# A change to a kernel

A Trainium2 kernel in Tile for eight cores. Each change is traced through the code before it is run; then its result is given, and at the end why.

## The inputs

From the reference program:

~~~python
kernel_name = 'mk_conv_preact_d1_conv_nchw128_fff1d3'
_drawn_inputs = setup_float32
def setup_float32(seed: int = 0):
    np.random.seed(seed)
    _w = jnp.asarray
    def _rec_inputs():
        import jax
        import jax.numpy as jnp
        _gk = jax.random.key(0)
        x = -0.0003972 + 0.9999 * jax.random.normal(jax.random.fold_in(_gk, 1), (64, 128, 64, 25), jnp.float32)
        return x
    x = _rec_inputs()
    def _L0_conv_setup():
        import jax, jax.numpy as jnp
        import numpy as np
        N_HEAD = 8
        key = jax.random.key(0)
        ks = jax.random.split(key, 5)
        N, C, T, V = (64, 128, 64, 25)
        x = jax.random.normal(ks[0], (N, C, T, V), dtype=jnp.float32)
        Wa = jax.random.normal(ks[1], (C, C), dtype=jnp.float32) * (1.0 / np.sqrt(C))
        ba = jax.random.normal(ks[2], (C,), dtype=jnp.float32) * 0.01
        Wp = jax.random.normal(ks[3], (C, C), dtype=jnp.float32) * (1.0 / np.sqrt(C))
        bp = jax.random.normal(ks[4], (C,), dtype=jnp.float32) * 0.01
        temp = jnp.ones((N_HEAD, 1), dtype=jnp.float32)
        denom_bias = jnp.zeros((N_HEAD, 1, 1), dtype=jnp.float32)
        return {'x': x, 'Wa': Wa, 'ba': ba, 'Wp': Wp, 'bp': bp, 'temp': temp, 'denom_bias': denom_bias}
    _L0_conv_all = _L0_conv_setup()
    _L0_conv_in = {k: v for k, v in _L0_conv_all.items() if k in ('Wa', 'ba', 'Wp', 'bp', 'temp', 'denom_bias', )}
    del _L0_conv_all
    return {
        "x": x,
        "L0_conv_Wa": _L0_conv_in["Wa"],
        "L0_conv_ba": _L0_conv_in["ba"],
        "L0_conv_Wp": _L0_conv_in["Wp"],
        "L0_conv_bp": _L0_conv_in["bp"],
        "L0_conv_temp": _L0_conv_in["temp"],
        "L0_conv_denom_bias": _L0_conv_in["denom_bias"],
    }
def setup_float32(seed=0):
    import zlib
    import numpy as np
    out = dict(_drawn_inputs(seed))
    spreads = {'L0_conv_temp': (1.0, 0.6), 'L0_conv_denom_bias': (0.0, 2.0)}
    factors = {'L0_conv_Wa': 25.622, 'L0_conv_ba': 200.0, 'L0_conv_Wp': 25.876, 'L0_conv_bp': 8.0}
    for name, (base, spread) in spreads.items():
        noise = np.random.default_rng([zlib.crc32(name.encode()), seed]).standard_normal(out[name].shape)
        drawn = base * np.exp(spread * noise) if base else spread * noise
        out[name] = jnp.asarray(drawn.astype(out[name].dtype))
    for name, factor in factors.items():
        out[name] = (out[name] * factor).astype(out[name].dtype)
    return out
def setup_inputs():
    return {k: jnp.asarray(v).astype(jnp.bfloat16) for k, v in setup_float32(0).items()}
~~~

## The kernel

This version passes the check below.

~~~python
import numpy as np
import ml_dtypes
from concourse import mybir, bass
from concourse.libnrt import PhysicalAddress, get_dma_mask_from_physical, logical_to_physical_core_id
BF = mybir.dt.bfloat16
F32 = mybir.dt.float32
F16 = mybir.dt.float16
A = mybir.AluOpType
AF = mybir.ActivationFunctionType
AX = mybir.AxisListType.X
EPS_DEN = 1e-8
NB = 13
T = 1600
HALF = [(0, 7), (7, 13)]
LO = [0, 896]
LEN = [896, 704]
RING = 4
P = 9.5
W0, W1, T0, TOT1, C0, C1, SM0, TOT2, D0, D1, O0, X0 = 4, 1.5, 6, 9.5, 10.5, 1.5, 14, 21, 22.5, 1.5, 26, 30
def input_shard_spec():
    return {"x": (("core_a", "core_b", "hbm"), None, None, None)}
def blk_tokens(b):
    return (1472, 1600) if b == 12 else (128 * b, 128 * b + 128)
def const_bf16():
    i = np.arange(128)
    eye = np.eye(128)
    tri = (i[:, None] <= i[None, :]).astype(np.float32)
    late = (i[:, None] >= 64).astype(np.float32)
    head = (i[:, None] // 16 == np.arange(8)[None, :]).astype(np.float32)
    oneh = np.zeros((128, 12, 12))
    for b in range(12):
        oneh[:, b, b] = 1
    cols = [eye, tri, tri * late, np.ones((128, 128)), np.ones((128, 128)) * late, head, oneh.reshape(128, 144)]
    return np.concatenate(cols, axis=1).astype(ml_dtypes.bfloat16)
def const_carry():
    cm = np.zeros((44, T), np.float32)
    t = np.arange(T)
    for k in range(12):
        cm[k] = cm[32 + k] = t >= 128 * (k + 1)
    return cm.astype(ml_dtypes.bfloat16)
def const_select():
    m = np.zeros((NB, 8, NB, 8, 16), np.float32)
    for b in range(NB):
        for h in range(8):
            m[b, h, b, h] = -1.0
    return m.reshape(104, NB * 128).astype(np.float16)
def const_f32():
    i = np.arange(128)
    eye = np.eye(128)
    avg = (i[:, None] // 4 == i[None, :] // 4) * 0.25
    return np.concatenate([eye, avg, np.ones((128, 128))], axis=1).astype(np.float32)
def kernel(tc, ins, outs):
    nc = tc.nc
    ctx = nc.allow_low_precision(reason="bf16 operands of fp32 accumulations")
    with ctx:
        _kernel(tc, nc, ins, outs)
def _kernel(tc, nc, ins, outs):
    V, S, G, PE = nc.vector, nc.scalar, nc.gpsimd, nc.tensor
    xv = ins["x"].rearrange("n c t v -> n c (t v)")
    ov = outs[0].rearrange("n c t v -> n c (t v)")
    cb_d = nc.inline_tensor(const_bf16(), name="cb_d")
    sel_d = nc.inline_tensor(const_select(), name="sel_d")
    cc_d = nc.inline_tensor(const_carry(), name="cc_d")
    cf_d = nc.inline_tensor(const_f32(), name="cf_d")
    with tc.sbuf_pool(name="const", bufs=1) as cp, \
            tc.sbuf_pool(name="land", bufs=1) as lp, \
            tc.sbuf_pool(name="work", bufs=2) as wp, \
            tc.psum_pool(name="big", bufs=3) as bigp, \
            tc.psum_pool(name="sm", bufs=2) as smp:
        S.preload_act_table_set("natural_log_exp_and_others")
        xs = [cp.tile([128, T], BF, name=f"x{s}") for s in range(8)]
        land = [lp.tile([128, 7, T], BF, name=f"land{k}") for k in range(RING)]
        cb = cp.tile([128, 5 * 128 + 152], BF, name="cb")
        cf = cp.tile([128, 384], F32, name="cf")
        cm = cp.tile([44, T], BF, name="cm")
        sel = cp.tile([104, NB, 128], F16, name="sel")
        wa_n = cp.tile([128, 128], BF, name="wa_n")
        wp_n = cp.tile([128, 128], BF, name="wp_n")
        vec = cp.tile([128, 2], BF, name="vec")
        tmpb = cp.tile([128, 8], BF, name="tmpb")
        nc.sync.dma_start(out=xs[0][:], in_=xv[0])
        nc.scalar.dma_start(out=cf[:], in_=cf_d[:])
        nc.scalar.dma_start(out=cb[:], in_=cb_d[:])
        nc.sync.dma_start(out=wa_n[:], in_=ins["L0_conv_Wa"][:, :])
        nc.sync.dma_start(out=wp_n[:], in_=ins["L0_conv_Wp"][:, :])
        nc.sync.dma_start(out=vec[:, 0:1], in_=ins["L0_conv_ba"][:].unsqueeze(1))
        nc.sync.dma_start(out=vec[:, 1:2], in_=ins["L0_conv_bp"][:].unsqueeze(1))
        nc.sync.dma_start(out=tmpb[:], in_=ins["L0_conv_temp"][:, :].rearrange("h o -> o h").to_broadcast([128, 8]))
        nc.scalar.dma_start(out=cm[:], in_=cc_d[:])
        nc.scalar.dma_start(out=sel[:], in_=sel_d[:].rearrange("k (b c) -> k b c", c=128))
        for s in range(1, 8):
            nc.sync.dma_start(out=xs[s][:], in_=xv[s])
        eye, tri, tri12, ones, ones64 = (cb[:, 128 * k:128 * k + 128] for k in range(5))
        oneh = cb[:, 648:792]
        eyef, avgf, onesf = (cf[:, 128 * k:128 * k + 128] for k in range(3))
        waT = cp.tile([128, 128], BF, name="waT")
        wpT = cp.tile([128, 128], BF, name="wpT")
        tb = cp.tile([128, 8], BF, name="tb")
        bias = cp.tile([128, 2], F32, name="bias")
        t0 = smp.tile([128, 1024], BF, name="T", tag="s")
        PE.transpose(t0[:, 0:128], wa_n[:], eye)
        PE.transpose(t0[:, 128:256], wp_n[:], eye)
        V.tensor_copy(out=waT[:], in_=t0[:, 0:128])
        V.tensor_scalar(out=wpT[:], in0=t0[:, 128:256], scalar1=-1.0, scalar2=None, op0=A.mult)
        V.tensor_tensor(out=tb[:], in0=tmpb[:], in1=cb[:, 640:648], op=A.mult)
        V.tensor_copy(out=bias[:, 1:2], in_=vec[:, 1:2])
        s0 = smp.tile([128, 512], F32, name="sm", tag="s")
        PE.matmul(s0[:, 0:1], lhsT=waT[:], rhs=vec[:, 1:2], start=True, stop=True)
        V.tensor_tensor(out=bias[:, 0:1], in0=vec[:, 0:1], in1=s0[:, 0:1], op=A.subtract)
        crs = [cp.tile([44, 128], BF, name=f"cr{k}") for k in range(4)]
        for c in crs:
            V.memset(c[:], 0.0)
        def norm(s):
            st = wp.tile([128, 4, 6], F32, name="st")
            mv = wp.tile([128, 2], F32, name="mv")
            for k in range(4):
                V.bn_stats(out=st[:, k], in_=xs[s][:, 400 * k:400 * k + 400])
            V.bn_aggr(out=mv[:], in_=st[:])
            V.scalar_tensor_tensor(out=mv[:, 1:2], in0=mv[:, 0:1], scalar=mv[:, 0:1], in1=mv[:, 1:2],
                                   op0=A.mult, op1=A.add)
            p = smp.tile([128, 512], F32, name="sm", tag="s")
            PE.matmul(p[:, 0:2], lhsT=avgf, rhs=mv[:], start=True, stop=True)
            g = wp.tile([128, 4], F32, name="g")
            V.tensor_copy(out=g[:, 0:2], in_=p[:, 0:2])
            V.scalar_tensor_tensor(out=g[:, 2:3], in0=g[:, 0:1], scalar=g[:, 0:1], in1=g[:, 1:2],
                                   op0=A.mult, op1=A.subtract)
            S.activation(out=g[:, 3:4], in_=g[:, 2:3], func=AF.Ln, scale=-1.0, bias=epsb[:])
            r = wp.tile([128, 2], F32, name="r")
            S.activation(out=r[:, 0:1], in_=g[:, 3:4], func=AF.Exp, scale=-0.5)
            V.scalar_tensor_tensor(out=r[:, 1:2], in0=g[:, 0:1], scalar=r[:, 0:1], in1=bias[:, 1:2],
                                   op0=A.mult, op1=A.subtract, reverse1=True)
            xn = wp.tile([128, T], BF, name="xn", bufs=4)
            eng = V if s == 0 else G
            eng.tensor_scalar(out=xn[:], in0=xs[s][:], scalar1=r[:, 0:1], scalar2=r[:, 1:2], op0=A.mult, op1=A.add)
            return xn
        epsb = cp.tile([128, 1], F32, name="epsb")
        V.memset(epsb[:], 1e-5)
        tinyb = cp.tile([128, 1], F32, name="tinyb")
        V.memset(tinyb[:], 1e-18)
        def totals(stat, cr):
            p = smp.tile([128, 512], F32, name="tot", tag="s")
            for b in range(12):
                PE.matmul(p[0:12, 0:128], lhsT=oneh[:, 12 * b:12 * b + 12], rhs=stat[:, b], start=b == 0, stop=b == 11)
            V.tensor_copy(out=cr[0:12, :], in_=p[0:12, 0:128])
            V.tensor_tensor(out=cr[32:44, :], in0=p[0:12, 0:128], in1=cr[0:12, :], op=A.subtract)
        def cumsum(stat, cr, h):
            b0, b1 = HALF[h]
            p = bigp.tile([128, 1024], F32, name="big")
            for b in range(b0, b1):
                c0 = 128 * (b - b0)
                w = 64 if b == 12 else 128
                m = tri12[:, 64:128] if b == 12 else tri
                PE.matmul(p[:, c0:c0 + w], lhsT=stat[:, b], rhs=m, start=c0 % 512 == 0, stop=False,
                          skip_group_check=True)
            for c0 in range(0, LEN[h], 512):
                w = min(512, LEN[h] - c0)
                PE.matmul(p[:, c0:c0 + w], lhsT=cr[:], rhs=cm[:, LO[h] + c0:LO[h] + c0 + w],
                          start=False, stop=True, skip_group_check=True)
            return p
        def sample(s):
            xn = norm(s)
            w = wp.tile([128, T], BF, name="w", bufs=4)
            sq = wp.tile([128, T], BF, name="sq", bufs=3)
            sqT = wp.tile([128, NB, 128], BF, name="sqT")
            for h in range(2):
                yield W0 + h * W1
                p = bigp.tile([128, 1024], F32, name="big")
                for c0 in range(0, LEN[h], 512):
                    n = min(512, LEN[h] - c0)
                    PE.matmul(p[:, c0:c0 + n], lhsT=waT[:], rhs=xn[:, LO[h] + c0:LO[h] + c0 + n], start=True, stop=True)
                sl = slice(LO[h], LO[h] + LEN[h])
                S.activation(out=w[:, sl], in_=p[:, 0:LEN[h]], func=AF.Identity, bias=bias[:, 0:1])
                eng = V if s == 0 else G
                eng.tensor_tensor(out=sq[:, sl], in0=w[:, sl], in1=w[:, sl], op=A.mult)
                yield T0 + h * W1
                tp = smp.tile([128, 1024], BF, name="T", tag="s")
                b0, b1 = HALF[h]
                for b in range(b0, b1):
                    a, z = blk_tokens(b)
                    PE.transpose(tp[:, 128 * (b - b0):128 * (b - b0) + 128], sq[:, a:z], eye)
                V.tensor_copy(out=sqT[:, b0:b1], in_=tp[:, 0:128 * (b1 - b0)].rearrange("p (b c) -> p b c", c=128))
            yield TOT1
            totals(sqT, crs[2 * (s % 2)])
            ratio = wp.tile([128, T], BF, name="ratio")
            for h in range(2):
                sl = slice(LO[h], LO[h] + LEN[h])
                yield C0 + h * C1
                p = cumsum(sqT, crs[2 * (s % 2)], h)
                l = wp.tile([128, 896], F32, name="l")
                S.activation(out=l[:, 0:LEN[h]], in_=p[:, 0:LEN[h]], func=AF.Ln, bias=tinyb[:])
                S.activation(out=ratio[:, sl], in_=l[:, 0:LEN[h]], func=AF.Exp, scale=-1.0)
                V.tensor_scalar(out=ratio[:, sl], in0=ratio[:, sl], scalar1=1e12, scalar2=None, op0=A.min)
                V.tensor_tensor(out=ratio[:, sl], in0=ratio[:, sl], in1=sq[:, sl], op=A.mult)
            sq1 = wp.tile([128, NB, 128], BF, name="sq1", bufs=3)
            V.tensor_scalar(out=sq1[:], in0=sqT[:], scalar1=1.0, scalar2=None, op0=A.add)
            yield SM0
            p = smp.tile([128, 512], F32, name="sm", tag="s")
            for b in range(NB):
                a, z = blk_tokens(b)
                PE.matmul(p[:, 8 * b:8 * b + 8], lhsT=ratio[:, a:z], rhs=tb[:], start=True, stop=True)
            tv = p[:, 0:104].rearrange("p (b h) -> p b h", h=8)
            mx = wp.tile([128, 8], F32, name="mx")
            V.tensor_reduce(out=mx[:], in_=p[:, 0:104].rearrange("p (b h) -> p h b", h=8), axis=AX, op=A.max)
            PE.transpose(p[0:8, 224:352], mx[:], eyef)
            m8 = wp.tile([8, 1], F32, name="m8")
            V.tensor_reduce(out=m8[:], in_=p[0:8, 224:352], axis=AX, op=A.max)
            dg = wp.tile([8, 8], F32, name="dg")
            V.tensor_scalar(out=dg[:], in0=eyef[0:8, 0:8], scalar1=m8[:], scalar2=None, op0=A.mult)
            PE.matmul(p[:, 352:360], lhsT=onesf[0:8, :], rhs=dg[:], start=True, stop=True)
            V.tensor_copy(out=mx[:], in_=p[:, 352:360])
            q = wp.tile([128, NB, 8], F32, name="q")
            V.tensor_tensor(out=q[:], in0=tv, in1=mx[:].unsqueeze(1).to_broadcast([128, NB, 8]), op=A.subtract)
            e = wp.tile([128, NB, 8], BF, name="e")
            S.activation(out=e[:], in_=q[:], func=AF.Exp)
            c = p[:, 112:224].rearrange("p (b h) -> p b h", h=8)
            PE.matmul(c[:, 0:12], lhsT=tri, rhs=e[:, 0:12], start=True, stop=False, skip_group_check=True)
            PE.matmul(c[:, 12], lhsT=tri12, rhs=e[:, 12], start=False, stop=False, skip_group_check=True)
            PE.matmul(c[:, 13], lhsT=ones64, rhs=e[:, 12], start=False, stop=False, skip_group_check=True)
            for b in range(12):
                PE.matmul(c[:, b + 1:14], lhsT=ones, rhs=e[:, b].unsqueeze(1).to_broadcast([128, 13 - b, 8]),
                          start=False, stop=b == 11, skip_group_check=True)
            ez = wp.tile([128, 8], F32, name="ez")
            V.tensor_scalar(out=ez[:], in0=c[:, 13], scalar1=EPS_DEN, scalar2=None, op0=A.mult)
            d = wp.tile([128, 14, 8], F32, name="d")
            V.tensor_tensor(out=d[:], in0=c, in1=ez[:].unsqueeze(1).to_broadcast([128, 14, 8]), op=A.add)
            S.activation(out=d[:], in_=d[:], func=AF.Ln)
            V.tensor_tensor(out=q[:], in0=q[:], in1=d[:, 0:13], op=A.add)
            V.tensor_tensor(out=q[:], in0=q[:], in1=d[:, 13:14].to_broadcast([128, NB, 8]), op=A.subtract)
            PE.transpose(p[0:104, 384:512], q[:].rearrange("p b h -> p (b h)"), eyef)
            qT = wp.tile([104, 128], F16, name="qT")
            V.tensor_scalar(out=qT[:], in0=p[0:104, 384:512], scalar1=-1000.0, scalar2=None, op0=A.max)
            pr = wp.tile([128, NB, 128], BF, name="pr")
            G.tensor_tensor(out=pr[:].rearrange("p b (h d) -> p (b h) d", d=16),
                            in0=sq1[:].rearrange("p b (h d) -> p (b h) d", d=16),
                            in1=e[:].rearrange("p b h -> p (b h)").unsqueeze(2).to_broadcast([128, 104, 16]), op=A.mult)
            V.tensor_tensor(out=pr[0:1, 0].rearrange("p (h d) -> p h d", d=16),
                            in0=pr[0:1, 0].rearrange("p (h d) -> p h d", d=16),
                            in1=ez[0:1].unsqueeze(2).to_broadcast([1, 8, 16]), op=A.add)
            yield TOT2
            totals(pr, crs[2 * (s % 2) + 1])
            y = wp.tile([128, T], BF, name="y")
            for h in range(2):
                sl = slice(LO[h], LO[h] + LEN[h])
                yield D0 + h * D1
                p = cumsum(pr, crs[2 * (s % 2) + 1], h)
                S.activation(out=p[:, 0:LEN[h]], in_=p[:, 0:LEN[h]], func=AF.Ln)
                b0, b1 = HALF[h]
                for b in range(b0, b1):
                    c0 = 128 * (b - b0)
                    n = 64 if b == 12 else 128
                    PE.matmul(p[:, c0:c0 + n], lhsT=sel[:, b], rhs=qT[:, 128 - n:128], start=False, stop=True,
                              skip_group_check=True)
                r = wp.tile([128, 896], BF, name="r2")
                S.activation(out=r[:, 0:LEN[h]], in_=p[:, 0:LEN[h]], func=AF.Exp, scale=-1.0)
                V.tensor_tensor(out=y[:, sl], in0=r[:, 0:LEN[h]], in1=w[:, sl], op=A.mult)
            for h in range(2):
                sl = slice(LO[h], LO[h] + LEN[h])
                yield O0 + h * D1
                o = bigp.tile([128, 1024], F32, name="big")
                for c0 in range(0, LEN[h], 512):
                    n = min(512, LEN[h] - c0)
                    a = LO[h] + c0
                    PE.matmul(o[:, c0:c0 + n], lhsT=wpT[:], rhs=y[:, a:a + n], start=True, stop=False)
                    PE.matmul(o[:, c0:c0 + n], lhsT=eye, rhs=xn[:, a:a + n], start=False, stop=True)
                V.scalar_tensor_tensor(out=xs[s][:, sl], in0=o[:, 0:LEN[h]], scalar=0.0, in1=xs[s][:, sl],
                                       op0=A.max, op1=A.add)
        def exchange(cc, s, sem):
            dst_t = land[s % RING]
            for arm in tc.SwitchCoreId([mybir.EngineType.Pool, mybir.EngineType.SP], n=128):
                rank = arm.logical % 8
                base = arm.logical - rank
                phys = [logical_to_physical_core_id(base + r, arm.node_id_4, trn_type="TRN2") for r in range(8)]
                if rank == 0:
                    cc.wait_entry_barrier(synchronizes=[dst_t[:]])
                    nc.sync.dma_start(out=ov[s], in_=xs[s][:])
                    inc = sum(bin(get_dma_mask_from_physical(phys[r], phys[0])).count("1") for r in range(1, 8))
                    cc.wait_inc(sem, inc, acquire=[dst_t[:]])
                    for r in range(1, 8):
                        nc.sync.dma_start(out=ov[8 * r + s], in_=dst_t[:, r - 1])
                else:
                    dst = PhysicalAddress.from_phys(phys[0], node_id=arm.node_id_4)
                    cc.remote_dma(dst_t[:, rank - 1], xs[s][:], remote_sem=sem, pid=dst.pnc, routing_id=dst.rid,
                                  dma_engine_mask=get_dma_mask_from_physical(phys[rank], phys[0]))
        group = [list(range(8))]
        work = [(P * s, s, sample(s)) for s in range(8)]
        def until(time):
            while work and min(w[:2] for w in work) < (time, 0):
                k = min(range(len(work)), key=lambda k: work[k][:2])
                t, s, gen = work[k]
                off = next(gen, None)
                if off is None:
                    del work[k]
                else:
                    work[k] = (P * s + off, s, gen)
        with tc.collective(replica_groups=group, alternate_barrier_sems=True, shared_outs=[t[:] for t in land],
                           sems=RING) as cc:
            for s in range(RING):
                until(P * s + X0)
                exchange(cc, s, cc.sems[s])
        for s in range(RING, 8):
            with tc.collective(replica_groups=group, alternate_barrier_sems=True, shared_outs=[land[s % RING][:]],
                               sems=1) as cc:
                until(P * s + X0)
                exchange(cc, s, cc.sems[0])
~~~

## The check

Each version is built for the chip and then run in the instruction-level simulator with its race detector on. The run must end, and the outputs must be finite and agree with the reference within bounds. A version can fail by a data race, a semaphore race, a deadlock, NaN or inf, wrong values, a read of memory that it has not written, or a refusal by the build. The simulator fills memory that was never written with NaN and refuses most reads of bytes that still belong to an earlier tile. Tile gives a tile its slot at its first write; tiles of one tag take their slots in the order in which the code first writes them, while other ready work may be reordered; a deadlock over slots is found when the kernel is built.

## Change 1, to the kernel above

~~~diff
--- before.py
+++ after.py
@@ -11,12 +11,13 @@
 EPS_DEN = 1e-8
 NB = 13
 T = 1600
-HALF = [(0, 7), (7, 13)]
-LO = [0, 896]
-LEN = [896, 704]
+HALF = [(0, 6), (6, 13)]
+LO = [0, 768]
+LEN = [768, 832]
 RING = 4
 P = 9.5
-W0, W1, T0, TOT1, C0, C1, SM0, TOT2, D0, D1, O0, X0 = 4, 1.5, 6, 9.5, 10.5, 1.5, 14, 21, 22.5, 1.5, 26, 30
+XN, W0, W1, T0, TOT1, C1, SM0, SM1, SM2, PR, TOT2, D1, Y0, O0, X0 = (
+    1, 4, 1.5, 6, 9.5, 11, 14, 17, 20, 18, 21.5, 23, 25, 26, 30)
 def input_shard_spec():
     return {"x": (("core_a", "core_b", "hbm"), None, None, None)}
 def blk_tokens(b):
@@ -27,10 +28,7 @@
     tri = (i[:, None] <= i[None, :]).astype(np.float32)
     late = (i[:, None] >= 64).astype(np.float32)
     head = (i[:, None] // 16 == np.arange(8)[None, :]).astype(np.float32)
-    oneh = np.zeros((128, 12, 12))
-    for b in range(12):
-        oneh[:, b, b] = 1
-    cols = [eye, tri, tri * late, np.ones((128, 128)), np.ones((128, 128)) * late, head, oneh.reshape(128, 144)]
+    cols = [eye, tri, tri * late, np.ones((128, 128)), np.ones((128, 128)) * late, head]
     return np.concatenate(cols, axis=1).astype(ml_dtypes.bfloat16)
 def const_carry():
     cm = np.zeros((44, T), np.float32)
@@ -39,11 +37,12 @@
         cm[k] = cm[32 + k] = t >= 128 * (k + 1)
     return cm.astype(ml_dtypes.bfloat16)
 def const_select():
-    m = np.zeros((NB, 8, NB, 8, 16), np.float32)
+    m = np.zeros((NB + 1, 8, NB, 8, 16), np.float32)
     for b in range(NB):
         for h in range(8):
             m[b, h, b, h] = -1.0
-    return m.reshape(104, NB * 128).astype(np.float16)
+            m[NB, h, b, h] = 1.0
+    return m.reshape(112, NB * 128).astype(np.float16)
 def const_f32():
     i = np.arange(128)
     eye = np.eye(128)
@@ -70,10 +69,10 @@
         S.preload_act_table_set("natural_log_exp_and_others")
         xs = [cp.tile([128, T], BF, name=f"x{s}") for s in range(8)]
         land = [lp.tile([128, 7, T], BF, name=f"land{k}") for k in range(RING)]
-        cb = cp.tile([128, 5 * 128 + 152], BF, name="cb")
+        cb = cp.tile([128, 5 * 128 + 8], BF, name="cb")
         cf = cp.tile([128, 384], F32, name="cf")
         cm = cp.tile([44, T], BF, name="cm")
-        sel = cp.tile([104, NB, 128], F16, name="sel")
+        sel = cp.tile([112, NB, 128], F16, name="sel")
         wa_n = cp.tile([128, 128], BF, name="wa_n")
         wp_n = cp.tile([128, 128], BF, name="wp_n")
         vec = cp.tile([128, 2], BF, name="vec")
@@ -91,7 +90,6 @@
         for s in range(1, 8):
             nc.sync.dma_start(out=xs[s][:], in_=xv[s])
         eye, tri, tri12, ones, ones64 = (cb[:, 128 * k:128 * k + 128] for k in range(5))
-        oneh = cb[:, 648:792]
         eyef, avgf, onesf = (cf[:, 128 * k:128 * k + 128] for k in range(3))
         waT = cp.tile([128, 128], BF, name="waT")
         wpT = cp.tile([128, 128], BF, name="wpT")
@@ -110,55 +108,78 @@
         crs = [cp.tile([44, 128], BF, name=f"cr{k}") for k in range(4)]
         for c in crs:
             V.memset(c[:], 0.0)
-        def norm(s):
-            st = wp.tile([128, 4, 6], F32, name="st")
-            mv = wp.tile([128, 2], F32, name="mv")
-            for k in range(4):
-                V.bn_stats(out=st[:, k], in_=xs[s][:, 400 * k:400 * k + 400])
-            V.bn_aggr(out=mv[:], in_=st[:])
-            V.scalar_tensor_tensor(out=mv[:, 1:2], in0=mv[:, 0:1], scalar=mv[:, 0:1], in1=mv[:, 1:2],
-                                   op0=A.mult, op1=A.add)
-            p = smp.tile([128, 512], F32, name="sm", tag="s")
-            PE.matmul(p[:, 0:2], lhsT=avgf, rhs=mv[:], start=True, stop=True)
-            g = wp.tile([128, 4], F32, name="g")
-            V.tensor_copy(out=g[:, 0:2], in_=p[:, 0:2])
-            V.scalar_tensor_tensor(out=g[:, 2:3], in0=g[:, 0:1], scalar=g[:, 0:1], in1=g[:, 1:2],
-                                   op0=A.mult, op1=A.subtract)
-            S.activation(out=g[:, 3:4], in_=g[:, 2:3], func=AF.Ln, scale=-1.0, bias=epsb[:])
-            r = wp.tile([128, 2], F32, name="r")
-            S.activation(out=r[:, 0:1], in_=g[:, 3:4], func=AF.Exp, scale=-0.5)
-            V.scalar_tensor_tensor(out=r[:, 1:2], in0=g[:, 0:1], scalar=r[:, 0:1], in1=bias[:, 1:2],
-                                   op0=A.mult, op1=A.subtract, reverse1=True)
-            xn = wp.tile([128, T], BF, name="xn", bufs=4)
-            eng = V if s == 0 else G
-            eng.tensor_scalar(out=xn[:], in0=xs[s][:], scalar1=r[:, 0:1], scalar2=r[:, 1:2], op0=A.mult, op1=A.add)
-            return xn
         epsb = cp.tile([128, 1], F32, name="epsb")
         V.memset(epsb[:], 1e-5)
         tinyb = cp.tile([128, 1], F32, name="tinyb")
         V.memset(tinyb[:], 1e-18)
-        def totals(stat, cr):
-            p = smp.tile([128, 512], F32, name="tot", tag="s")
+        mvs = cp.tile([128, 8, 2], F32, name="mvs")
+        rs = cp.tile([128, 2, 8], F32, name="rs")
+        qs = [cp.tile([128, NB + 1, 8], F32, name=f"q{k}") for k in range(3)]
+        for q in qs:
+            V.memset(q[:, NB], 0.0)
+        def stats(s):
+            st = wp.tile([128, 4, 6], F32, name="st")
+            for k in range(4):
+                V.bn_stats(out=st[:, k], in_=xs[s][:, 400 * k:400 * k + 400])
+            V.bn_aggr(out=mvs[:, s], in_=st[:])
+        def finish_stats(a, z):
+            n = z - a
+            mean, var = mvs[:, a:z, 0], mvs[:, a:z, 1]
+            m2 = wp.tile([128, 6], F32, name="m2")
+            V.tensor_tensor(out=m2[:, 0:n], in0=mean, in1=mean, op=A.mult)
+            V.tensor_tensor(out=var, in0=var, in1=m2[:, 0:n], op=A.add)
+            p = smp.tile([128, 512], F32, name="avg", tag="s")
+            PE.matmul(p[:, 0:2 * n], lhsT=avgf, rhs=mvs[:, a:z].rearrange("p s k -> p (s k)"), start=True, stop=True)
+            g = wp.tile([128, 6, 2], F32, name="g")
+            V.tensor_copy(out=g[:, 0:n].rearrange("p s k -> p (s k)"), in_=p[:, 0:2 * n])
+            V.tensor_tensor(out=m2[:, 0:n], in0=g[:, 0:n, 0], in1=g[:, 0:n, 0], op=A.mult)
+            V.tensor_tensor(out=m2[:, 0:n], in0=g[:, 0:n, 1], in1=m2[:, 0:n], op=A.subtract)
+            S.activation(out=m2[:, 0:n], in_=m2[:, 0:n], func=AF.Ln, bias=epsb[:])
+            S.activation(out=rs[:, 0, a:z], in_=m2[:, 0:n], func=AF.Exp, scale=-0.5)
+            V.tensor_tensor(out=m2[:, 0:n], in0=g[:, 0:n, 0], in1=rs[:, 0, a:z], op=A.mult)
+            V.tensor_scalar(out=rs[:, 1, a:z], in0=m2[:, 0:n], scalar1=-1.0, scalar2=bias[:, 1:2],
+                            op0=A.mult, op1=A.add)
+        def block_sums(stat, cr, p):
             for b in range(12):
-                PE.matmul(p[0:12, 0:128], lhsT=oneh[:, 12 * b:12 * b + 12], rhs=stat[:, b], start=b == 0, stop=b == 11)
-            V.tensor_copy(out=cr[0:12, :], in_=p[0:12, 0:128])
-            V.tensor_tensor(out=cr[32:44, :], in0=p[0:12, 0:128], in1=cr[0:12, :], op=A.subtract)
-        def cumsum(stat, cr, h):
-            b0, b1 = HALF[h]
+                if b < 6:
+                    PE.matmul(p[:, 128 * b:128 * b + 128], lhsT=stat[:, b], rhs=tri, start=b % 4 == 0, stop=False,
+                              skip_group_check=True)
+            for b in range(12):
+                PE.matmul(p[:, 1008 + b:1009 + b], lhsT=stat[:, b], rhs=ones[:, 0:1], start=False, stop=False,
+                          skip_group_check=True)
+            tot = wp.tile([128, 12], F32, name="tot")
+            V.tensor_copy(out=tot[:], in_=p[:, 1008:1020])
+            sp = p[0:12, 768:896]
+            PE.matmul(sp, lhsT=tot[:], rhs=eyef, start=False, stop=False, is_transpose=True, skip_group_check=True)
+            V.tensor_copy(out=cr[0:12, :], in_=sp)
+            V.tensor_tensor(out=cr[32:44, :], in0=sp, in1=cr[0:12, :], op=A.subtract)
+        def second_half(stat):
             p = bigp.tile([128, 1024], F32, name="big")
-            for b in range(b0, b1):
-                c0 = 128 * (b - b0)
+            for b in range(6, NB):
+                c0 = 128 * (b - 6)
                 w = 64 if b == 12 else 128
                 m = tri12[:, 64:128] if b == 12 else tri
                 PE.matmul(p[:, c0:c0 + w], lhsT=stat[:, b], rhs=m, start=c0 % 512 == 0, stop=False,
                           skip_group_check=True)
+            return p
+        def carry(p, cr, h):
             for c0 in range(0, LEN[h], 512):
                 w = min(512, LEN[h] - c0)
                 PE.matmul(p[:, c0:c0 + w], lhsT=cr[:], rhs=cm[:, LO[h] + c0:LO[h] + c0 + w],
                           start=False, stop=True, skip_group_check=True)
-            return p
+        SL = [slice(LO[h], LO[h] + LEN[h]) for h in range(2)]
+        def all_stats():
+            for s in range(8):
+                stats(s)
+                if s < 2:
+                    finish_stats(s, s + 1)
+                yield 2.5 * (s + 1)
+            finish_stats(2, 8)
         def sample(s):
-            xn = norm(s)
+            xn = wp.tile([128, T], BF, name="xn", bufs=4)
+            eng = V if s == 0 else G
+            eng.tensor_scalar(out=xn[:], in0=xs[s][:], scalar1=rs[:, 0, s:s + 1], scalar2=rs[:, 1, s:s + 1],
+                              op0=A.mult, op1=A.add)
             w = wp.tile([128, T], BF, name="w", bufs=4)
             sq = wp.tile([128, T], BF, name="sq", bufs=3)
             sqT = wp.tile([128, NB, 128], BF, name="sqT")
@@ -168,10 +189,9 @@
                 for c0 in range(0, LEN[h], 512):
                     n = min(512, LEN[h] - c0)
                     PE.matmul(p[:, c0:c0 + n], lhsT=waT[:], rhs=xn[:, LO[h] + c0:LO[h] + c0 + n], start=True, stop=True)
-                sl = slice(LO[h], LO[h] + LEN[h])
-                S.activation(out=w[:, sl], in_=p[:, 0:LEN[h]], func=AF.Identity, bias=bias[:, 0:1])
+                S.activation(out=w[:, SL[h]], in_=p[:, 0:LEN[h]], func=AF.Identity, bias=bias[:, 0:1])
                 eng = V if s == 0 else G
-                eng.tensor_tensor(out=sq[:, sl], in0=w[:, sl], in1=w[:, sl], op=A.mult)
+                eng.tensor_tensor(out=sq[:, SL[h]], in0=w[:, SL[h]], in1=w[:, SL[h]], op=A.mult)
                 yield T0 + h * W1
                 tp = smp.tile([128, 1024], BF, name="T", tag="s")
                 b0, b1 = HALF[h]
@@ -180,39 +200,45 @@
                     PE.transpose(tp[:, 128 * (b - b0):128 * (b - b0) + 128], sq[:, a:z], eye)
                 V.tensor_copy(out=sqT[:, b0:b1], in_=tp[:, 0:128 * (b1 - b0)].rearrange("p (b c) -> p b c", c=128))
             yield TOT1
-            totals(sqT, crs[2 * (s % 2)])
+            cr = crs[2 * (s % 2)]
+            p = bigp.tile([128, 1024], F32, name="big")
+            block_sums(sqT, cr, p)
             ratio = wp.tile([128, T], BF, name="ratio")
             for h in range(2):
-                sl = slice(LO[h], LO[h] + LEN[h])
-                yield C0 + h * C1
-                p = cumsum(sqT, crs[2 * (s % 2)], h)
-                l = wp.tile([128, 896], F32, name="l")
+                if h == 1:
+                    yield C1
+                    p = second_half(sqT)
+                carry(p, cr, h)
+                l = wp.tile([128, 832], F32, name="l")
                 S.activation(out=l[:, 0:LEN[h]], in_=p[:, 0:LEN[h]], func=AF.Ln, bias=tinyb[:])
-                S.activation(out=ratio[:, sl], in_=l[:, 0:LEN[h]], func=AF.Exp, scale=-1.0)
-                V.tensor_scalar(out=ratio[:, sl], in0=ratio[:, sl], scalar1=1e12, scalar2=None, op0=A.min)
-                V.tensor_tensor(out=ratio[:, sl], in0=ratio[:, sl], in1=sq[:, sl], op=A.mult)
+                S.activation(out=ratio[:, SL[h]], in_=l[:, 0:LEN[h]], func=AF.Exp, scale=-1.0)
+                V.tensor_scalar(out=ratio[:, SL[h]], in0=ratio[:, SL[h]], scalar1=1e12, scalar2=None, op0=A.min)
+                V.tensor_tensor(out=ratio[:, SL[h]], in0=ratio[:, SL[h]], in1=sq[:, SL[h]], op=A.mult)
             sq1 = wp.tile([128, NB, 128], BF, name="sq1", bufs=3)
             V.tensor_scalar(out=sq1[:], in0=sqT[:], scalar1=1.0, scalar2=None, op0=A.add)
             yield SM0
             p = smp.tile([128, 512], F32, name="sm", tag="s")
             for b in range(NB):
                 a, z = blk_tokens(b)
-                PE.matmul(p[:, 8 * b:8 * b + 8], lhsT=ratio[:, a:z], rhs=tb[:], start=True, stop=True)
-            tv = p[:, 0:104].rearrange("p (b h) -> p b h", h=8)
+                PE.matmul(p[:, 8 * b:8 * b + 8], lhsT=ratio[:, a:z], rhs=tb[:], start=b == 0, stop=False,
+                          skip_group_check=True)
             mx = wp.tile([128, 8], F32, name="mx")
             V.tensor_reduce(out=mx[:], in_=p[:, 0:104].rearrange("p (b h) -> p h b", h=8), axis=AX, op=A.max)
-            PE.transpose(p[0:8, 224:352], mx[:], eyef)
+            PE.matmul(p[0:8, 256:384], lhsT=mx[:], rhs=eyef, start=False, stop=False, is_transpose=True,
+                      skip_group_check=True)
             m8 = wp.tile([8, 1], F32, name="m8")
-            V.tensor_reduce(out=m8[:], in_=p[0:8, 224:352], axis=AX, op=A.max)
+            V.tensor_reduce(out=m8[:], in_=p[0:8, 256:384], axis=AX, op=A.max)
             dg = wp.tile([8, 8], F32, name="dg")
-            V.tensor_scalar(out=dg[:], in0=eyef[0:8, 0:8], scalar1=m8[:], scalar2=None, op0=A.mult)
-            PE.matmul(p[:, 352:360], lhsT=onesf[0:8, :], rhs=dg[:], start=True, stop=True)
-            V.tensor_copy(out=mx[:], in_=p[:, 352:360])
-            q = wp.tile([128, NB, 8], F32, name="q")
-            V.tensor_tensor(out=q[:], in0=tv, in1=mx[:].unsqueeze(1).to_broadcast([128, NB, 8]), op=A.subtract)
+            V.tensor_scalar(out=dg[:], in0=eyef[0:8, 0:8], scalar1=m8[:], scalar2=-1.0, op0=A.mult, op1=A.mult)
+            PE.matmul(p[:, 0:104].rearrange("p (b h) -> p b h", h=8), lhsT=onesf[0:8, :],
+                      rhs=dg[:].unsqueeze(1).to_broadcast([8, NB, 8]), start=False, stop=True, skip_group_check=True)
+            q = qs[s % 3]
             e = wp.tile([128, NB, 8], BF, name="e")
-            S.activation(out=e[:], in_=q[:], func=AF.Exp)
-            c = p[:, 112:224].rearrange("p (b h) -> p b h", h=8)
+            S.activation(out=e[:].rearrange("p b h -> p (b h)"), in_=p[:, 0:104], func=AF.Exp)
+            V.tensor_copy(out=q[:, 0:NB].rearrange("p b h -> p (b h)"), in_=p[:, 0:104])
+            yield SM1
+            p = smp.tile([128, 512], F32, name="C", tag="s")
+            c = p[:, 0:112].rearrange("p (b h) -> p b h", h=8)
             PE.matmul(c[:, 0:12], lhsT=tri, rhs=e[:, 0:12], start=True, stop=False, skip_group_check=True)
             PE.matmul(c[:, 12], lhsT=tri12, rhs=e[:, 12], start=False, stop=False, skip_group_check=True)
             PE.matmul(c[:, 13], lhsT=ones64, rhs=e[:, 12], start=False, stop=False, skip_group_check=True)
@@ -224,25 +250,31 @@
             d = wp.tile([128, 14, 8], F32, name="d")
             V.tensor_tensor(out=d[:], in0=c, in1=ez[:].unsqueeze(1).to_broadcast([128, 14, 8]), op=A.add)
             S.activation(out=d[:], in_=d[:], func=AF.Ln)
-            V.tensor_tensor(out=q[:], in0=q[:], in1=d[:, 0:13], op=A.add)
-            V.tensor_tensor(out=q[:], in0=q[:], in1=d[:, 13:14].to_broadcast([128, NB, 8]), op=A.subtract)
-            PE.transpose(p[0:104, 384:512], q[:].rearrange("p b h -> p (b h)"), eyef)
-            qT = wp.tile([104, 128], F16, name="qT")
-            V.tensor_scalar(out=qT[:], in0=p[0:104, 384:512], scalar1=-1000.0, scalar2=None, op0=A.max)
+            yield PR
             pr = wp.tile([128, NB, 128], BF, name="pr")
             G.tensor_tensor(out=pr[:].rearrange("p b (h d) -> p (b h) d", d=16),
                             in0=sq1[:].rearrange("p b (h d) -> p (b h) d", d=16),
                             in1=e[:].rearrange("p b h -> p (b h)").unsqueeze(2).to_broadcast([128, 104, 16]), op=A.mult)
-            V.tensor_tensor(out=pr[0:1, 0].rearrange("p (h d) -> p h d", d=16),
+            G.tensor_tensor(out=pr[0:1, 0].rearrange("p (h d) -> p h d", d=16),
                             in0=pr[0:1, 0].rearrange("p (h d) -> p h d", d=16),
                             in1=ez[0:1].unsqueeze(2).to_broadcast([1, 8, 16]), op=A.add)
+            yield SM2
+            V.tensor_tensor(out=q[:], in0=q[:], in1=d[:], op=A.add)
+            p = smp.tile([128, 512], F32, name="qt", tag="s")
+            PE.transpose(p[0:112, 0:128], q[:].rearrange("p b h -> p (b h)"), eyef)
+            qT = wp.tile([112, 128], F16, name="qT")
+            V.tensor_scalar(out=qT[:], in0=p[0:112, 0:128], scalar1=-1000.0, scalar2=None, op0=A.max)
+            V.memset(q[:, NB], 0.0)
             yield TOT2
-            totals(pr, crs[2 * (s % 2) + 1])
+            cr = crs[2 * (s % 2) + 1]
+            p = bigp.tile([128, 1024], F32, name="big")
+            block_sums(pr, cr, p)
             y = wp.tile([128, T], BF, name="y")
             for h in range(2):
-                sl = slice(LO[h], LO[h] + LEN[h])
-                yield D0 + h * D1
-                p = cumsum(pr, crs[2 * (s % 2) + 1], h)
+                if h == 1:
+                    yield D1
+                    p = second_half(pr)
+                carry(p, cr, h)
                 S.activation(out=p[:, 0:LEN[h]], in_=p[:, 0:LEN[h]], func=AF.Ln)
                 b0, b1 = HALF[h]
                 for b in range(b0, b1):
@@ -250,19 +282,18 @@
                     n = 64 if b == 12 else 128
                     PE.matmul(p[:, c0:c0 + n], lhsT=sel[:, b], rhs=qT[:, 128 - n:128], start=False, stop=True,
                               skip_group_check=True)
-                r = wp.tile([128, 896], BF, name="r2")
+                r = wp.tile([128, 832], BF, name="r2")
                 S.activation(out=r[:, 0:LEN[h]], in_=p[:, 0:LEN[h]], func=AF.Exp, scale=-1.0)
-                V.tensor_tensor(out=y[:, sl], in0=r[:, 0:LEN[h]], in1=w[:, sl], op=A.mult)
+                V.tensor_tensor(out=y[:, SL[h]], in0=r[:, 0:LEN[h]], in1=w[:, SL[h]], op=A.mult)
             for h in range(2):
-                sl = slice(LO[h], LO[h] + LEN[h])
-                yield O0 + h * D1
+                yield O0 + h * W1
                 o = bigp.tile([128, 1024], F32, name="big")
                 for c0 in range(0, LEN[h], 512):
                     n = min(512, LEN[h] - c0)
                     a = LO[h] + c0
                     PE.matmul(o[:, c0:c0 + n], lhsT=wpT[:], rhs=y[:, a:a + n], start=True, stop=False)
                     PE.matmul(o[:, c0:c0 + n], lhsT=eye, rhs=xn[:, a:a + n], start=False, stop=True)
-                V.scalar_tensor_tensor(out=xs[s][:, sl], in0=o[:, 0:LEN[h]], scalar=0.0, in1=xs[s][:, sl],
+                V.scalar_tensor_tensor(out=xs[s][:, SL[h]], in0=o[:, 0:LEN[h]], scalar=0.0, in1=xs[s][:, SL[h]],
                                        op0=A.max, op1=A.add)
         def exchange(cc, s, sem):
             dst_t = land[s % RING]
@@ -282,7 +313,7 @@
                     cc.remote_dma(dst_t[:, rank - 1], xs[s][:], remote_sem=sem, pid=dst.pnc, routing_id=dst.rid,
                                   dma_engine_mask=get_dma_mask_from_physical(phys[rank], phys[0]))
         group = [list(range(8))]
-        work = [(P * s, s, sample(s)) for s in range(8)]
+        work = [(-1, 0, all_stats())] + [(P * s + XN, s, sample(s)) for s in range(8)]
         def until(time):
             while work and min(w[:2] for w in work) < (time, 0):
                 k = min(range(len(work)), key=lambda k: work[k][:2])
~~~

### Trace

1. Inventory, in diff order.
 - HALF/LO/LEN: the split becomes 768 + 832 tokens. The time constants change; XN, SM1, SM2, PR and Y0 are new.
 - `oneh` is dropped; `cb` shrinks to 648 columns.
 - `sel` grows to 112 rows, with +1 rows at block index 13.
 - `norm` becomes `stats`/`finish_stats` with persistent `mvs` and `rs`; `qs` holds three persistent tiles.
 - `totals`/`cumsum` become `block_sums`, `second_half` and `carry`, sharing one two-bank "big" tile for half 0.
 - `sample`: softmax accumulates the negated max in PSUM; the "sm" tile splits into "sm", "C" and "qt", all tag "s"; the `ez` add moves to G.
 - `work` gains `all_stats`.

2. Split. HALF (0,6) covers tokens 0..767; (6,13) covers 768..1599, including block 12 at 1472..1600. W matmuls for h=1 write columns 0..511 and 512..831, one bank each. The transpose tile takes 7·128 = 896 of 1024 bf16 columns. `l` and `r2` at 832 hold both lengths. Every slice fits.

3. `cb`: `tb` still reads `cb[:, 640:648]`, the head columns, and the array is 5·128+8 = 648 wide. No remaining line uses `oneh`. Removed names C0 and D0 have no readers left either; Y0 is unused.

4. Is `rs` written before `sample` reads it? `work` starts with `(-1, 0, all_stats())`.
 - At -1: stats(0), finish_stats(0,1), yield 2.5. Sample 0 starts at 1 and reads column 0.
 - At 2.5: stats(1), finish_stats(1,2). Sample 1 starts at 10.5.
 - Stats(7) runs at 17.5 and yields 20. Sample 2 starts at 9.5·2+1 = 20, a tie. The key is `work[k][:2]`: (20.0, 0) against (20.0, 2), so `finish_stats(2, 8)` comes first.
 
 Both numbers are exact in binary. The tie is decided by the second key element, safely.

5. Could stats read `xs` after the output overwrote it? The first overwrite is sample 0 at O0 = 26; stats(7) was emitted at 17.5.

6. `finish_stats` arithmetic for (2,8): n = 6, `mean` and `var` are [128,6] with step 2, `m2` is [128,6], and the matmul writes 12 columns. Var+mean² is averaged, and g1 − g0² is the variance; Ln adds eps; Exp(−0.5) gives the scale; rs1 = −g0·r + bias. That equals the removed `reverse1` form. For n = 1 the shapes still agree.

7. `block_sums` PSUM bits. Banks are columns 0..511 and 512..1023. b=0 starts bank 0, b=4 starts bank 1 at column 512; b=5 writes 640..767 with start False onto clear bits. Sums go to 1008+b, columns 1008..1019, with bits cleared by b=4 over all four quadrants because M = 128: the Trainium skill's PSUM page says `first_mm` clears the whole bank on the written quadrants and a matmul without it overwrites where the bit is clear. So stale data does not add in. The PE issue order is b=0..5, then the sums, and PSUM writes land in issue order.

8. Transpose into `p[0:12, 768:896]`, start False. lhsT `tot` [128,12], rhs `eyef` [128,128], out [12,128]: orientation matches in.T @ identity, all F32. Would it disturb bits of columns 512..767, which `carry` must add to? The same PSUM page gives the clearing regardless of flag for 1- and 2-byte transposes only; this one is fp32, and its bits at 768..895 were clear. Columns 768..895 are outside `carry(p, cr, 0)`, which writes 0..511 and 512..767. The `sel` matmuls for blocks 0..5 also end at 767.

9. Value of `tot`: stat.T @ ones column gives per-channel sums of blocks 0..11, and the transpose puts block b on row b, as the removed one-hot group did. Rows 0..11 and 32..43 of `cr` are rewritten, others stay at the memset zero. `carry` reads all of `cr`, so it follows both Vector writes, which also finish the reads of `sp` in bank 1. Tile orders different engines on one bank.

10. `second_half`: b=6 at 0 and b=10 at 512 start their banks; b=12 writes 768..831. `carry` adds 0..511 and 512..831 with `cm` from 768 to 1600. Each column was written first.

11. Softmax "sm" tile, one bank: start only at b=0, so columns 8..103 overwrite clear bits. The fp32 transpose goes to 256..383, rows 0..7, clear bits. Then `dg` = −max on the diagonal, K = 8, broadcast [8,13,8], adds onto columns 0..103 whose bits are set. Result: logits minus max. Are reads before a stop legal? The PSUM rules quoted above also allow a synchronised read mid-group, and every such matmul carries `skip_group_check=True`. Scalar Exp and Vector copy both read this bank; Tile serialises them.

12. `q`: column 13 is memset to 0 before first use; rows 0..12 are copied; `q + d` over 14 rows makes row 13 ln(total). The transpose has 112 rows; `sel` gives −(q+d_b) + d13, the removed expression's negative. Clamping at −1000 now precedes subtracting d13, where total ≥ about 1 and ≤ 1600, so d13 lies in 0..7.4: masked terms still give zero. The fp16 rounding of 7.4 adds about 0.002 absolute, modest beside bf16. The memset restoring 0 follows the transpose read in program order on the same tile; reuse is three samples later.

13. `ez` add on G: SBUF operands only, partition 0 in both Pool instructions, so the same core; legal memory. `ez` comes from the SM1 step, before PR.

14. Slots. Every "s" and "big" tile is written and last read within one generator step, so later tiles of a tag never precede a reader's producer. PSUM: 3·4 KiB + 2·2 KiB = 16 KiB, unchanged. `xn`, 4 slots: written at 1, last read at 27.5, rewritten at 39. `w`: 4, 23, 42. `pr`, 2 slots: 18, 23, 37. `y`: 21.5, 27.5, 40.5. `sq1`, 3 slots: 11, 18, 39.5. `e`: 14, 18, 33. No cycle appears.

15. SBUF, near its limit, by difference in padded bytes: `cb` −288, `l` −512, `r2` −256, `q` +512 (1344 against 832), `mv` −64, `r` −64, `g` +64, `m2` +64, `mvs` +64, `rs` +64, `tot` +128. Net −288, so less than the passing total.

16. The exchange, its barriers and semaphores are untouched; outputs end at 27.5 before X0 = 30.

17. Weighing: no fault was found. The riskiest access is the fp32 transpose with start False inside a bank holding half-open cumulative sums; `start=b % 4 == 0` at b=4 and its separate columns 768..895 close it. Whether the builder accepts every keyword of that call is not visible. The forecast is a pass.

Verdict before the run: it passes the check (chance of passing: 80 in 100).

### Result

The version passed the check.

## Why change 1 passed

A near version read memory that it had not written, or went out of bounds:

~~~text
concourse.bass_interp.WorkerFailure: Worker process crashed during simulation: 1 (exit code 1), 2 (exit code 1), 3 (exit code 1), 4 (exit code 1), 5 (exit code 1), 6 (exit code 1), 7 (exit code 1), 8 (exit code 1)
Worker 1 raised RuntimeError: Attempt to read data for sbuf tensor mvs_173 (id: 36) accessed memory that's partially uninitialized
(The other workers' errors are in this exception's `raised`, and on stderr.)
~~~

From that version to this one:

~~~diff
--- before.py
+++ after.py
@@ -17,6 +17,6 @@
 RING = 4
 P = 9.5
-BN, FIN, XN, W0, W1, T0, TOT1, C1, SM0, SM1, SM2, PR, TOT2, D1, Y0, O0, X0 = (
-    0, 0, 1, 4, 1.5, 6, 9.5, 11, 14, 17, 20, 18, 21.5, 23, 25, 26, 30)
+XN, W0, W1, T0, TOT1, C1, SM0, SM1, SM2, PR, TOT2, D1, Y0, O0, X0 = (
+    1, 4, 1.5, 6, 9.5, 11, 14, 17, 20, 18, 21.5, 23, 25, 26, 30)
 def input_shard_spec():
     return {"x": (("core_a", "core_b", "hbm"), None, None, None)}
@@ -169,14 +169,12 @@
                           start=False, stop=True, skip_group_check=True)
         SL = [slice(LO[h], LO[h] + LEN[h]) for h in range(2)]
+        def all_stats():
+            for s in range(8):
+                stats(s)
+                if s < 2:
+                    finish_stats(s, s + 1)
+                yield 2.5 * (s + 1)
+            finish_stats(2, 8)
         def sample(s):
-            stats(s)
-            yield FIN if s < 2 else 6 - P
-            if s == 0:
-                finish_stats(0, 1)
-            elif s == 1:
-                finish_stats(1, 2)
-            elif s == 2:
-                finish_stats(2, 8)
-            yield XN
             xn = wp.tile([128, T], BF, name="xn", bufs=4)
             eng = V if s == 0 else G
@@ -316,5 +314,5 @@
                                   dma_engine_mask=get_dma_mask_from_physical(phys[rank], phys[0]))
         group = [list(range(8))]
-        work = [(min(P * s, 3 * s), s, sample(s)) for s in range(8)]
+        work = [(-1, 0, all_stats())] + [(P * s + XN, s, sample(s)) for s in range(8)]
         def until(time):
             while work and min(w[:2] for w in work) < (time, 0):
~~~

`mvs` is where it could most easily have broken. `finish_stats(2, 8)` reads six columns at once, so `stats(2)` to `stats(7)` must all be emitted first.

In the near version each `sample(s)` ran its own `stats(s)`, starting at `min(P * s, 3 * s)`. Sample 2 ran `stats(2)` at 6, then yielded `6 - P`, giving key 19 − 3.5 = 15.5, where it called `finish_stats(2, 8)`. Samples 6 and 7 start only at 18 and 21, so columns 6 and 7 were unwritten. The message names `mvs_173` as "partially uninitialized"; the instruction is likely the first one over `mvs[:, a:z, 0]`, though the message does not name it.

In this version one generator, `all_stats`, runs `for s in range(8): stats(s)` and only then `finish_stats(2, 8)`. `stats(7)` is emitted at 17.5 and the finish at 20. Sample 2 also starts at 9.5·2 + 1 = 20, but `work[k][:2]` compares (20.0, 0) with (20.0, 2), so `rs` is written before `xn` reads it.

The deciding rule comes from the code and the message: the read must come later in emission order than the writes that fill the columns it reads. Tile orders accesses by that order and cannot supply a producer that is emitted later.

The trace in hindsight. Step 4 decided it: it ran the `all_stats` keys to `stats(7)` at 17.5 and settled the tie at 20, so `finish_stats(2, 8)` follows every `stats`; in the near version that call came at 15.5, before `stats(6)` and `stats(7)`. The riskiest access that step 17 names, the fp32 transpose, is a different one and also held. The pass settles, for the builder and simulator, step 17's doubt about the `is_transpose=True, skip_group_check=True` call. Step 8's claim that an fp32 transpose with start False clears no bits was read from a rule stated for 1- and 2-byte elements; the simulator agrees, and the chip was not run.

To carry over. When per-item statistics are batched into one read over several columns, list the emission time of every column's writer and check that each precedes the batched read, and that a tie with the first consumer is broken the right way.
